# A change to a kernel

A Trainium2 kernel in raw Bass. Each change is traced through the code before it is run; then its result is given, and at the end why.

## The inputs

From the reference program:

~~~python
kernel_name = 'mk_prb_d4_jaxref_r8_d48a6e'
~~~

The reference program's inputs, by name, type and shape:

~~~text
L0_attn_x: float32 [4, 512, 128]
L0_attn_Wq: float32 [128, 128]
L0_attn_Wk: float32 [128, 128]
L0_attn_Wv: float32 [128, 128]
L0_attn_Wo: float32 [128, 128]
L0_attn_W_down_kv: float32 [128, 32]
L0_attn_W_up_k: float32 [32, 128]
L0_attn_W_up_v: float32 [32, 128]
L0_ffn_U1: float32 [128, 32]
L0_ffn_V1: float32 [32, 512]
L0_ffn_b1: float32 [512]
L0_ffn_U2: float32 [512, 32]
L0_ffn_V2: float32 [32, 128]
L0_ffn_b2: float32 [128]
L1_attn_u: float32 [128]
L1_attn_W: float32 [384, 128]
L1_attn_b: float32 [384]
L1_attn_gamma: float32 [128]
L1_attn_beta: float32 [128]
L1_ffn_w_gate: float32 [352, 128]
L1_ffn_w_up: float32 [352, 128]
L1_ffn_w_down: float32 [128, 352]
L2_attn_basis_q: float32 [32, 128]
L2_attn_phase_q: float32 [128, 32]
L2_attn_amp_q: float32 [128, 32]
L2_attn_basis_k: float32 [32, 128]
L2_attn_phase_k: float32 [128, 32]
L2_attn_amp_k: float32 [128, 32]
L2_attn_basis_v: float32 [32, 128]
L2_attn_phase_v: float32 [128, 32]
L2_attn_amp_v: float32 [128, 32]
L2_attn_basis_o: float32 [32, 128]
L2_attn_phase_o: float32 [128, 32]
L2_attn_amp_o: float32 [128, 32]
L2_ffn_router_w: float32 [128, 32]
L2_ffn_w_gate: float32 [32, 128, 96]
L2_ffn_w_up: float32 [32, 128, 96]
L2_ffn_w_down: float32 [32, 96, 128]
L2_ffn_sh_gate: float32 [128, 256]
L2_ffn_sh_up: float32 [128, 256]
L2_ffn_sh_down: float32 [256, 128]
L2_ffn_sh_gate_w: float32 [128, 1]
L3_attn_wq: float32 [128, 128]
L3_attn_bq: float32 [128]
L3_attn_wk: float32 [128, 128]
L3_attn_bk: float32 [128]
L3_attn_wv: float32 [128, 128]
L3_attn_bv: float32 [128]
L3_attn_wo: float32 [128, 128]
L3_attn_bo: float32 [128]
L3_attn_rot_cos: float32 [512, 4]
L3_attn_rot_sin: float32 [512, 4]
L3_ffn_Wg: float32 [128, 16]
L3_ffn_W1: float32 [16, 128, 256]
L3_ffn_b1: float32 [16, 256]
L3_ffn_W11: float32 [16, 128, 256]
L3_ffn_b11: float32 [16, 256]
L3_ffn_W2: float32 [16, 256, 128]
L3_ffn_b2: float32 [16, 128]
L3_ffn_Ws1: float32 [128, 512]
L3_ffn_bs1: float32 [512]
L3_ffn_Ws11: float32 [128, 512]
L3_ffn_bs11: float32 [512]
L3_ffn_Ws2: float32 [512, 128]
L3_ffn_bs2: float32 [128]
~~~

## The kernel

This version passes the check below. Parts that the changes do not touch are left out, as marked.

~~~python
import numpy as np
from contextlib import ExitStack
import concourse.bass as bass
from concourse import mybir
F32 = mybir.dt.float32
BF16 = mybir.dt.bfloat16
I32 = mybir.dt.int32
ALU = mybir.AluOpType
ACT = mybir.ActivationFunctionType
AX = mybir.AxisListType
NB, S, D = 4, 512, 128
NT = NB * S // 128
# ... lines 13 to 19 left out
        self.value, self.after = 0, {}
    def up(self, *event):
        self.value += self.by
        self.after[event] = self.value
        return self.sem, self.by
    def mark(self, *event):
        self.after[event] = self.value
class Engine:
    def __init__(self, e, dry=False):
        self.e, self.dry, self.passed = e, dry, {}
    def wait_ge(self, signal, *event):
        value = signal.after.get(event, 0) if self.dry else signal.after[event]
        if value > self.passed.get(signal, 0):
            self.passed[signal] = value
            self.e.wait_ge(signal.sem, value)
    def wait_last(self, signal):
        if signal.value > self.passed.get(signal, 0):
            self.passed[signal] = signal.value
            self.e.wait_ge(signal.sem, signal.value)
# ... lines 39 to 44 left out
def build(nc, ctx, T, out):
    def sb(name, shape, dt=F32):
        return ctx.enter_context(nc.sbuf_tensor(name, shape, dt))
    signals = []
    def signal(name, by=1):
        signals.append(Signal(ctx.enter_context(nc.semaphore(name)), by))
# ... lines 51 to 81 left out
    sd = sb("sd", [128, NT])
    rs = sb("rs", [128, NT])
# ... lines 84 to 93 left out
    bank = [PS[:, i, :] for i in range(8)]
# ... lines 95 to 111 left out
    xd = [dram(f"xd{i}", (n * 128, 128)) for i, n in enumerate((NT2, NT3))]
    yd = [dram(f"yd{i}", (n * 128, 128)) for i, n in enumerate((NT2, NT3))]
# ... lines 114 to 136 left out
    XMs.append(QK[:, 0, :].rearrange("p (n d) -> p n d", n=4))
# ... lines 138 to 197 left out
    W1, W1F, W2A, W2, W3A, W3 = loads("w1"), loads("w1f"), loads("w2a"), loads("w2"), loads("w3a"), loads("w3")
    W2S, W3S = loads("w2s"), loads("w3s")
    B3, SEL, B2IN, B2UP, B2DN, B3UP, B3DN = (loads(n) for n in ("b3", "sel", "b2in", "b2up", "b2dn", "b3up", "b3dn"))
    SPLIT_OUT = [loads(f"split{i}") for i in range(2)]
    STACK = [loads(f"stack{i}") for i in range(4)]
    MAXROW = [loads(f"maxrow{i}") for i in range(2)]
# ... lines 204 to 210 left out
    LN, XT_V, CLIP, ROWMAX, MISC_V, PARTS_V, FIN, XW = (signal("dve_" + n) for n in ("ln", "xt", "clip", "rowmax", "misc", "parts", "fin", "x"))
    FF_V, GATE_V, SCAN, CARRY, ROUTE, GATED, YO_V, COMB = (signal("dve_" + n) for n in ("ff", "gate", "scan", "carry", "route", "gated", "yo", "comb"))
    SQ, XT_A, EXP, EVAC, MISC_A, FF_A, GATE_A, TANH, ROUTE_A = (signal("act_" + n) for n in ("sqrt", "xt", "exp", "evac", "misc", "ff", "gate", "tanh", "route"))
    STEP_H, XG_A, HT_A = signal("act_step"), signal("act_xg"), signal("act_ht")
    SET, PARTS_P, BIAS_P, NEGMAX = signal("pool_set"), signal("pool_parts"), signal("pool_bias"), signal("pool_negmax")
    TURN0 = 3
    VALUES0 = {(g, kt): 4 * g + 4 + TURN0 + min(kt, 2) if g < 15 else 67 for g in range(16) for kt in range(4)}
# ... lines 218 to 236 stand in the diff
        todo = {}
        if layer == 0:
            for g in range(16):
                n = VALUES0[g, 3]
                todo.setdefault(n, []).append(("out4", g))
                todo.setdefault(n + 1, []).append(("divide", g))
                if g % 4 == 3:
                    for i, name in enumerate(("otok", "proj", "add")):
                        todo.setdefault(n + 2 + i, []).append((name, g // 4))
            for b in range(1, 4):
# ... lines 247 to 269 stand in the diff
        return PC[:, (4 * k + j + 256 * (layer - 2)) % 12, :]
    def at(layer, k):
        return (layer, k) if k >= 0 else (layer - 1, k + 64)
    def group(layer, g):
        return (layer, g) if g >= 0 else (layer - 1, g + 16)
    early = early3()
    prep_steps = {0: 5, 2: 4, 3: 4}
    side = {layer: beside(layer) for layer in (0, 2, 3)}
# ... lines 278 to 281 left out
    def expert_steps(lx):
        nsh, G, ni = len(shared[lx]), groups[lx], items[lx]
        steps = [[("hidden", 0)], [("gated", 0)]]
        for i in range(ni):
            r = G * (i - nsh + 4)
            steps.append(([("rows", r)] if r >= 0 and r % 2 == 0 and r < ntiles[lx] else []) + [("hturned", i)])
            steps.append([("hidden", i + 1)] if i + 1 < ni else [])
            steps.append(([("gated", i + 1)] if i + 1 < ni else []) + ([("turned", i + 2)] if nsh <= i + 2 < ni else []))
            steps.append([("down", i)])
        steps += [[] for _ in range(10)]
        pairs = 16 * topk[lx]
        for i in range(pairs + 6):
            steps.append(([("combine", i - 6)] if i >= 6 else []) + ([("gather", i)] if i < pairs else []))
            steps += [[]] if lx or i < 22 else [[], []]
        return steps
    def spread(steps, first, rate):
        slots, credit, at = {}, 0.0, 0
        for n in range(first, STEPS):
            for i in range(4):
                credit += rate
                while credit >= 1.0:
                    credit -= 1.0
                    slots.setdefault((n, i), []).extend(steps[at] if at < len(steps) else [])
                    at += 1
        return slots, [t for s in steps[at:] for t in s]
# ... lines 307 to 324 stand in the diff
    def place(t, *tasks):
        between.setdefault(t, []).extend(tasks)
    for i in range(6):
        for s_ in range(10):
            place(10 * i + s_, ("w", i, s_))
# ... lines 330 to 369 left out
    def pe_program(pe):
# ... lines 371 to 375 left out
        def turned(bk, sources):
            for j, s in enumerate(sources):
                ins = e.transpose(bank[bk][0:s.shape[-1], j * 128:j * 128 + s.shape[0]], s, ident[0:s.shape[0], 0:s.shape[0]])
            return ins
        def mm(o, l, r, first=True, last=True):
            return e.matmul(o, l, r, start=first, stop=last)
        def to_features(layer, which=range(4)):
# ... lines 383 to 391 left out
            pe.wait_ge(LN, "out", 3, 4 * b + 3)
            turned(bk, [XN[:, 4 * b + j, :] for j in range(4)]).then_inc(*XT_P.up(3, b))
            free[bk] = [(XT_A if b % 2 else XT_V, 3, b)]
        def early3(name, b, *more):
            if name == "features":
# ... lines 397 to 402 stand in the diff
                turned(2, [W4[:, i, :] for i in range(4)]).then_inc(*MISC.up("w3"))
                free[2] = [(MISC_V, "w3")]
        def wait_xt(layer, b):
            pe.wait_ge(XT_A if b % 2 else XT_V, layer, b)
        def prep0_first():
# ... lines 408 to 444 left out
        def prep2(b, i):
# ... lines 446 to 455 left out
                mm(bank[2], wT2[32:64, :], resT[32:64, :]).then_inc(*MISC.up("k", 2, b))
                free[2] = [(MISC_A, "k", 2, b)]
            else:
                for j in range(4):
                    ins = mm(bank[2][:, 128 * j:128 * j + 128], resT[64:96, 128 * j:128 * j + 128], wT2[64:96, :])
                ins.then_inc(*MISC.up("v", 2, b))
                free[2] = [(MISC_V, "v", 2, b)]
        def prep3(b, i):
            bk = 2 if b else (3, 4, 2, 2)[i]
            claim(bk)
            if i < 2:
                wait_xt(3, b)
                pe.wait_ge(MISC_V, "rope")
                pe.wait_ge(SET, "ones")
                mm(bank[bk], wr3[:, i, :], XT[:, bs(b)], True, False)
                for h in (0, 256):
                    ins = mm(bank[bk][:, h:h + 256], br3[:, 128 * i:128 * i + 128], ones[:, :], False, h > 0)
                ins.then_inc(*MISC.up("qk"[i], 3, b))
                free[bk] = [(MISC_A, "qk"[i], 3, b)]
            elif i == 3:
                for j in range(4):
                    o = bank[bk][:, 128 * j:128 * j + 128]
                    mm(o, XT[:, 512 * b + 128 * j:512 * b + 128 * j + 128], wT3[:, 0, :], True, False)
                    ins = mm(o, ones[:, 0:128], brow[:, 256:384], False, True)
                ins.then_inc(*MISC.up("v", 3, b))
                free[bk] = [(MISC_V, "v", 3, b), (MISC_A, "v", 3, b)]
# ... lines 482 to 485 left out
            turned(bk, [fin[:, 128 * j:128 * j + 128] for j in range(4)]).then_inc(*MISC.up("x", layer, b))
            free[bk] = [(XW, "x", layer, b)]
        def aside(layer, task):
            name, g, *more = task
# ... lines 490 to 495 stand in the diff
                turned(bk, [OT4[:, 128 * j:128 * j + 128] for j in range(4)]).then_inc(*MISC.up("out", layer, g))
                free[bk] = [(MISC_V, "out", layer, g)]
            elif name == "otok":
                claim(bk)
                turned(bk, [Otok[:, j, :] for j in range(4)]).then_inc(*MISC.up("otok", layer, g))
                free[bk] = [(MISC_A, "otf", layer, g)]
            elif name == "proj":
                claim(bk)
                if layer == 0:
                    pe.wait_ge(CONST, "all")
                    ins = mm(bank[bk], W4[:, 3, :], OTf[:, :])
                    free[bk] = [(FIN, 0, g)]
                elif layer == 2:
                    ins = mm(bank[bk][0:32, :], baT2[:, 96:128], OTf[:, :])
                    free[bk] = [(MISC_V, "lat", g)]
                else:
                    ins = mm(bank[bk], wT3[:, 1, :], OTf[:, :])
                    free[bk] = [(MISC_A, "fin", 3, g)]
                ins.then_inc(*MISC.up("proj", layer, g))
            elif name == "proj2":
                claim(bk)
                mm(bank[bk], woT2[:, :], lat).then_inc(*MISC.up("proj2", g))
                free[bk] = [(MISC_A, "fin", 2, g)]
            elif name == "add":
                back_to_x(layer, g)
            elif name == "maxrow":
                claim(bk)
                pe.wait_ge(ROWMAX, "split", layer, g)
                pe.wait_ge(SET, "identb")
                e.transpose(bank[bk].bitcast(BF16)[0:48, 0:128], ms[:, g % 2, :], identb[:, :]).then_inc(*MISC.up("maxrow", layer, g))
                free[bk] = [(MISC_A, "maxrow", layer, g)]
        def value0(g, kt):
# ... lines 528 to 535 left out
            if kt == 3:
                ins.then_inc(*VALUE.up(0, g))
                free[bk] = [(MISC_A, "out4", 0, g)]
        def value(layer, k):
# ... lines 540 to 550 left out
            if kt == 3:
                free[7] = [(MISC_A, "out4", layer, g)]
# ... lines 553 to 594 left out
        def attention0():
            for n in range(64 + 10):
# ... lines 597 to 622 left out
                for task in side[0].get(n, ()):
                    aside(0, task)
        def logits(lx, layer, half):
            w, ncol, bk = (rw, wg3)[lx], (33, 16)[lx], 3 + half
# ... lines 627 to 630 left out
            for n in range(8):
                ins = mm(bank[bk][:, 33 * n:33 * n + ncol], XT[:, 1024 * half + 128 * n:1024 * half + 128 * n + 128], w)
            ins.then_inc(*MISC.up("logits", layer, half))
            free[bk] = [(ROUTE, "logits", lx, half)]
# ... lines 635 to 646 left out
        def expert_step(lx, task):
# ... lines 648 to 678 left out
            elif name == "turned":
# ... lines 680 to 682 left out
                for g in range(G):
                    r = G * (i - nsh) + g
                    if not pe.dry:
                        v = nc.values_load(TE[0:1, r:r + 1], engines=[mybir.EngineType.PE], min_val=0, max_val=nexps[lx] - 1,
                                           skip_runtime_bounds_check_because="a count of experts, cut to the last one on the chip")
# ... lines 688 to 729 left out
        def step(layer, n, i):
            lx, k, at_ = layer - 2, n - LAG, 4 * n + i - ROUTE_LATE[layer]
# ... lines 732 to 745 left out
            if i == 2 and 1 <= k <= 64:
                value(layer, k - 1)
            if at_ in LOGITS:
                logits(lx, layer, LOGITS.index(at_))
            if at_ == RANK_AT:
# ... lines 751 to 760 stand in the diff
        to_features(0, (1, 2, 3))
        feed0_out()
        attention0()
        MISC.mark("end0")
        def tokens1(b):
# ... lines 766 to 831 left out
        for t in range(S):
            for task in between.get(t, ()):
# ... lines 834 to 837 left out
        for i in range(4):
            prep2(0, i)
        both(step, beside_step, early3, expert_step)
    def dve_program(dve):
# ... lines 842 to 844 left out
        def norm(layer, source, target, ready):
# ... lines 846 to 853 left out
            e.tensor_scalar(sd[:, :], mv[:, :, 1], 1e-5, None, ALU.add).then_inc(*LN.up("var", layer))
            dve.wait_ge(SQ, layer)
            e.reciprocal(rs[:, :], sd[:, :]).then_inc(*LN.up())
            dve.wait_last(LN)
        def scaled(n, source, target, *event):
            e.tensor_scalar(target[:, n, :], source[:, n, :], mv[:, n, 0:1], rs[:, n:n + 1], ALU.subtract, ALU.mult).then_inc(*LN.up(*event))
        def x_last(n):
            if n in written:
                dve.wait_ge(XW, *written[n])
        def to_features(layer, which=(0, 2)):
# ... lines 864 to 870 stand in the diff
                dve.wait_ge(SET, "v9")
            if layer < 3:
                e.tensor_copy(V9[:, b % 2, :, :, 0:8], bank[bk].rearrange("p (a h d) -> p a h d", a=4, d=8)).then_inc(*MISC_V.up("v", layer, b))
# ... lines 874 to 881 stand in the diff
            if i == 0:
                dve.wait_ge(MISC_A, "k", layer, 0)
                if layer == 3:
                    dve.wait_ge(SPLIT_OUT[1], 2, 3)
                e.tensor_copy(parts[:, 0, :, :], QK[:, :, :]).then_inc(*PARTS_V.up())
# ... lines 887 to 894 left out
        def back_to_x(layer, b):
# ... lines 896 to 898 left out
                written[n] = ("x", layer, b)
            xv = X[:, 4 * b:4 * b + 4, :].rearrange("p n d -> p (n d)")
            e.tensor_tensor(xv, bank[SIDE[layer]], xv, ALU.add).then_inc(*XW.up("x", layer, b))
        def aside(layer, task):
            name, g, *more = task
# ... lines 904 to 909 stand in the diff
                dve.wait_ge(MISC, "out", layer, g)
                dve.wait_last(MISC_V)
                if layer == 2 and g == 0:
                    dve.wait_ge(ZERO, "all")
                e.reciprocal(rl[:, :, :], v[:, :, :, 8]).then_inc(*MISC_V.up())
                dve.wait_last(MISC_V)
                if hg == 0 and (layer == 3 or g >= 4):
                    last = group(layer, g - 1)
                    dve.wait_ge(MISC, "otok", last[0], last[1] // 4)
# ... lines 919 to 922 left out
            elif name == "proj" and layer == 0:
                dve.wait_ge(MISC, "proj", 0, g)
# ... lines 925 to 930 left out
                e.tensor_tensor(fin[:, :], bank[7], YT[:, bs(g)], ALU.add).then_inc(*FIN.up(0, g))
            elif name == "proj" and layer == 2:
                dve.wait_ge(MISC, "proj", 2, g)
                if g:
                    dve.wait_ge(MISC, "proj2", g - 1)
                e.tensor_copy(lat, bank[2][0:32, :]).then_inc(*MISC_V.up("lat", g))
            elif name == "add":
                back_to_x(layer, g)
            elif name == "max":
                m, k = nmx[:, (g + layer - 2) % 3, :], ms[:, g % 2, :]
                dve.wait_last(ROWMAX)
                if layer == 3 or g >= 2:
                    dve.wait_ge(MISC, "maxrow", *group(layer, g - 2))
# ... lines 944 to 949 left out
                e.tensor_tensor(k[:, 32:48], mr[:, :], k[:, 16:32], ALU.subtract).then_inc(*ROWMAX.up("split", layer, g))
        def stats1(source, tiles, name):
            for n in tiles:
                e.bn_stats(st[:, n, :], source(n)).then_inc(*LN.up())
            dve.wait_last(LN)
            for n in tiles:
                e.bn_aggr(mv[:, n, :], st[:, n, :]).then_inc(*LN.up())
            dve.wait_last(LN)
            t = slice(tiles[0], tiles[-1] + 1)
            e.tensor_scalar(sd[:, t], mv[:, t, 1], 1e-5, None, ALU.add).then_inc(*LN.up("var", name, tiles[0]))
        def scaled1(source, target, tiles, name, out):
            t = slice(tiles[0], tiles[-1] + 1)
            dve.wait_ge(SQ, name, tiles[0])
            e.reciprocal(rs[:, t], sd[:, t]).then_inc(*LN.up())
            dve.wait_last(LN)
            for n in tiles:
                e.tensor_scalar(target(n), source(n), mv[:, n, 0:1], rs[:, n:n + 1], ALU.subtract, ALU.mult).then_inc(*LN.up(out, n))
        def tokens1(tiles):
            dve.wait_last(XW)
            stats1(lambda n: X[:, n, :], tiles, 1)
            yield
            dve.wait_last(FIN)
            scaled1(lambda n: X[:, n, :], lambda n: XN[:, n, :], tiles, 1, "out1")
            yield
            dve.wait_last(LN)
            stats1(lambda n: XN[:, n, :], tiles, "1b")
            yield
            dve.wait_ge(SPLIT_OUT[1], 0, 3)
            scaled1(lambda n: XN[:, n, :], lambda n: XMs[n // 4][:, n % 4, :], tiles, "1b", "out2")
            yield
        def attention0():
            ahead = tokens1(range(0, 12))
            dve.wait_ge(DECAY, "all")
            for n in range(64 + 10):
# ... lines 984 to 996 left out
                for task in side[0].get(n, ()):
                    aside(0, task)
        quarter = [0, 0]
        def routing(lx, layer):
# ... lines 1001 to 1006 left out
            def up(*event):
                return ROUTE.up(*event)
# ... lines 1009 to 1042 left out
            for n in range(16):
                dve.wait_last(ROUTE)
                e.tensor_tensor(mc[:, ne * (n + 1):ne * (n + 2)], mc[:, ne * n:ne * (n + 1)], mb[:, ne * n:ne * (n + 1)], ALU.add).then_inc(*up("counts", lx))
# ... lines 1046 to 1050 left out
            e.tensor_scalar(til, bank[4][:, 0:ne], 1.0 / 128.0, 0.49609375, ALU.mult, ALU.add).then_inc(*up("count", lx))
            yield
            dve.wait_last(ROUTE)
            e.tensor_scalar(til, til, MAGIC, None, ALU.add).then_inc(*up())
# ... lines 1055 to 1061 left out
            e.tensor_tensor_scan(inc, on_, til, 0.0, ALU.mult, ALU.add).then_inc(*up())
# ... lines 1063 to 1067 left out
            e.tensor_scalar(bas_, bas_, 128.0, 1.0, ALU.mult, ALU.add).then_inc(*up())
# ... lines 1069 to 1071 left out
            e.tensor_tensor(vs, bank[3][:, 0:16 * ne].rearrange("p (n e) -> p n e", e=ne), bas_.unsqueeze(1).broadcast_to([128, 16, ne]), ALU.add).then_inc(*up("rank", lx))
# ... lines 1073 to 1082 left out
            e.tensor_scalar(eqk, V8[:, :, 0:k], -1.0, None, ALU.add).then_inc(*up())
# ... lines 1084 to 1092 left out
            e.tensor_reduce(EQ[0:1, 0:ntile], cm, AX.X, ALU.add).then_inc(*up())
# ... lines 1094 to 1105 left out
            e.tensor_reduce(sd[:, :], ev, AX.X, ALU.add).then_inc(*up())
            yield
            dve.wait_last(ROUTE)
            e.reciprocal(rs[:, :], sd[:, :]).then_inc(*up())
            yield
            dve.wait_last(ROUTE)
            e.tensor_tensor(ev, ev, rs[:, :].unsqueeze(2).broadcast_to([128, 16, ne]), ALU.mult).then_inc(*up())
            yield
            eq = EQ[:, 0:16 * ne].rearrange("p (n e) -> p n e", e=ne)
            for j in range(k):
# ... lines 1116 to 1122 left out
                e.tensor_reduce(WJ[:, :, j], eq, AX.X, ALU.add).then_inc(*up())
                yield
            if ncol > ne:
                dve.wait_ge(ROUTE_A, "gate")
                e.tensor_scalar(SG[:, :], E[:, :, ne], 0.25, 0.25, ALU.mult, ALU.add).then_inc(*up())
# ... lines 1128 to 1131 left out
        def expert_step(lx, task):
            name = task[0]
            nsh, G, f = len(shared[lx]), groups[lx], ffs[lx]
            if name == "gated":
# ... lines 1136 to 1141 left out
                e.scalar_tensor_tensor(out=hb, in0=hb, scalar=1.0, in1=v[:, :, 0, :], op0=ALU.add, op1=ALU.mult).then_inc(*GATED.up())
                dve.wait_last(GATED)
                e.tensor_tensor(hb, hb, v[:, :, 1, :], ALU.mult).then_inc(*GATED.up(lx, i))
            elif name == "down":
# ... lines 1146 to 1148 left out
                if i < nsh:
# ... lines 1150 to 1152 left out
                    e.scalar_tensor_tensor(out=X[:, n, :], in0=o[:, 0:128], scalar=0.5 if lx else SG[:, n:n + 1], in1=X[:, n, :],
                                           op0=ALU.mult, op1=ALU.add).then_inc(*XW.up("shared", lx, i))
# ... lines 1155 to 1159 left out
            elif name == "combine":
# ... lines 1161 to 1165 left out
                e.scalar_tensor_tensor(out=X[:, n, :], in0=XG[:, i % 6 // 2, i % 2, :], scalar=WJ[:, n, j:j + 1], in1=X[:, n, :],
                                       op0=ALU.mult, op1=ALU.add).then_inc(*XW.up("routed", lx, i))
                written[n] = ("routed", lx, i)
        route = [routing(0, 2), routing(1, 3)]
        def step(layer, n, i):
            lx = layer - 2
            if n < 64:
                g, c = n // 4, 4 * (n % 4) + i
                if c == 0 and (lx or g >= 3):
                    dve.wait_ge(ROWMAX, "split", *group(layer, g - 3))
                dve.wait_ge(SCORE, layer, "max", n, i)
                e.tensor_reduce(nmx[:, (g + lx) % 3, c:c + 1], bank[(6, 0)[i % 2]], AX.X, ALU.max, negate=True).then_inc(*ROWMAX.up(layer, n, i))
            quarter[lx] = 4 * n + i - ROUTE_LATE[layer]
            if quarter[lx] >= ROUTE_FROM:
                for _ in range(3):
# ... lines 1181 to 1190 stand in the diff
            t4 = rtm[0:np_, 0:128].rearrange("p (g j) -> p g j", j=4)
            cb = rc[0:np_, :].unsqueeze(1).broadcast_to([np_, 32, 4])
            sb_ = rsn[0:np_, :].unsqueeze(1).broadcast_to([np_, 32, 4])
            re, im = s4[:, :, :, 0], s4[:, :, :, 1]
            dve.wait_last(MISC_V)
# ... lines 1196 to 1203 left out
            e.tensor_tensor(d4[:, :, :, 1], d4[:, :, :, 1], t4, ALU.add).then_inc(*MISC_V.up(*event))
        def early3(name, b, *more):
            tiles = range(4 * b, 4 * b + 4)
            t = slice(4 * b, 4 * b + 4)
            if name == "w3":
                dve.wait_ge(MISC, "w3")
                e.tensor_copy(w3t, bank[2][:, 0:256]).then_inc(*MISC_V.up())
                e.tensor_copy(wT[:, 256:512], bank[2][:, 256:512]).then_inc(*MISC_V.up("w3"))
            elif name == "rope":
                dve.wait_ge(W3A, "all")
                if b == 0:
                    rope(wT[:, 0:256], w3t, 128)
# ... lines 1216 to 1225 stand in the diff
                dve.wait_last(LN)
                e.tensor_scalar(sd[:, t], mv[:, t, 1], 1e-5, None, ALU.add).then_inc(*LN.up("var", 3, b))
# ... lines 1228 to 1236 stand in the diff
                    dve.wait_ge(XT_P, 3, b)
# ... lines 1238 to 1245 stand in the diff
            dve.wait_last(LN)
            for n in tiles:
                e.bn_aggr(mv[:, n, :], st[:, n, :]).then_inc(*LN.up())
            dve.wait_last(LN)
            t = slice(tiles[0], tiles[-1] + 1)
            e.tensor_scalar(sd[:, t], mv[:, t, 1], 1e-5, None, ALU.add).then_inc(*LN.up("var", 0, tiles[0]))
        def scaled0(tiles):
            t = slice(tiles[0], tiles[-1] + 1)
            dve.wait_ge(SQ, 0, tiles[0])
            e.reciprocal(rs[:, t], sd[:, t]).then_inc(*LN.up())
            dve.wait_last(LN)
            for n in tiles:
                scaled(n, X, XN, "out", 0, n)
# ... lines 1259 to 1270 left out
        e.tensor_tensor(W4[:, 1, :], W4[:, 1, :], W4[:, 2, :], ALU.add).then_inc(*MISC_V.up("wkv"))
# ... lines 1272 to 1278 left out
        values(0, 0)
# ... lines 1280 to 1288 left out
        e.tensor_scalar(YT[:, bs(0)], bank[6], b2c, None, ALU.add).then_inc(*FF_V.up("out", 0))
        attention0()
        CLIP.mark("end0")
        def features1(b):
            dve.wait_ge(XT_P, 1, b)
            e.tensor_scalar(XT[:, bs(b)], bank[4 + b], gam, bet, ALU.mult, ALU.add).then_inc(*XT_V.up(1, b))
        def gates1(b):
            dve.wait_ge(GATE_P, b, 0)
            e.tensor_scalar(D1[:, 0:511, b, 3], bank[0][:, 1:512], bl1[:, 0:1], -1.0, ALU.add, ALU.mult).then_inc(*GATE_V.up())
            e.tensor_scalar(a0[:, b:b + 1], bank[0][:, 0:1], bl1[:, 0:1], None, ALU.add).then_inc(*GATE_V.up(b, 0))
            dve.wait_ge(GATE_A, b, 1)
            e.tensor_scalar(D0[:, :, b, 2], sg[0], -0.5, -0.5, ALU.mult, ALU.add).then_inc(*GATE_V.up(b, 1))
            dve.wait_ge(GATE_A, b, 2)
            e.tensor_scalar(D0[:, 0:511, b, 3], sg[1][:, 1:512], 1.0, hu1, ALU.add, ALU.mult).then_inc(*GATE_V.up(b, 2))
        last = tokens1(range(12, 16))
        next(last)
        dve.wait_ge(W1, "all")
        e.tensor_scalar(hb1, bl1, 0.5, None, ALU.mult).then_inc(*GATE_V.up("half"))
        e.tensor_scalar(hu1, uu, -0.5, None, ALU.mult).then_inc(*GATE_V.up())
        features1(0)
        next(last)
        next(last)
        features1(1)
        next(last)
# ... lines 1313 to 1319 left out
        def quant(s, ngrp, dst, src, *event):
            v, m, am_, ri = qv[:, 0:16 * ngrp], qm[:, 0:16 * ngrp], qsc[:, 0:ngrp], qsc[:, ngrp:2 * ngrp]
            s3, v3, d3 = (x.rearrange("p (g k) -> p g k", k=16) for x in (src, v, dst))
# ... lines 1323 to 1327 left out
            elif s == 2:
                ins = e.reciprocal(ri, am_)
# ... lines 1330 to 1337 left out
            elif s == 7:
                ins = e.tensor_tensor(v, v, m, ALU.add)
# ... lines 1340 to 1348 left out
        def wave(s):
            dve.wait_last(FF_V)
            if s == 0:
                dve.wait_ge(W2A, "all")
                ins = e.tensor_scalar(nn, ph, 1.0 / two_pi, MAGIC, ALU.mult, ALU.add)
            elif s == 1:
                ins = e.tensor_scalar(nn, nn, MAGIC, None, ALU.subtract)
            elif s in (2, 3, 4):
                ins = e.scalar_tensor_tensor(out=rr, in0=nn, scalar=-(c1, c2, c3)[s - 2], in1=ph if s == 2 else rr, op0=ALU.mult, op1=ALU.add)
# ... lines 1358 to 1362 left out
            elif s == 8:
                ins = e.tensor_scalar(nn, nn, -2.0, 1.0, ALU.mult, ALU.add)
# ... lines 1365 to 1367 left out
        def feed1(task):
# ... lines 1369 to 1382 left out
            elif name == "h":
                n, s = task[1:]
                u = n % 2
                if s == 0:
                    dve.wait_ge(FF_A, "tanh", n)
                    e.scalar_tensor_tensor(out=hs[:, u, :], in0=hs[:, u, :], scalar=1.0, in1=bank[u][:, 0:352],
                                           op0=ALU.add, op1=ALU.mult).then_inc(*FF_V.up("h", n, 0))
# ... lines 1390 to 1401 left out
        for t in range(S):
# ... lines 1403 to 1408 left out
            for task in between.get(t, ()):
# ... lines 1410 to 1420 left out
        for n in range(NT):
            scaled(n, X, XN, "out", 2, n)
        to_features(2)
        for i in range(4):
            split(2, i)
        values(2, 0)
        both(step, beside_step, early3, expert_step)
        XW.mark("end")
    def act_program(act):
        e = act.e
        def root(layer):
            act.wait_ge(LN, "var", layer)
            e.sqrt(sd[:, :], sd[:, :]).then_inc(*SQ.up(layer))
# ... lines 1434 to 1442 left out
        def prep0(b, i):
            src = bank[7] if b else bank[(1, 0, 2, 3)[i]]
            if i == 0:
# ... lines 1446 to 1448 left out
                e.mul(QK[:, 0, :], src, sc).then_inc(*MISC_A.up("q", 0, b))
            elif i == 1:
                act.wait_ge(MISC, "kv", b)
                e.copy(R[:, :], src).then_inc(*MISC_A.up("kv", b))
            elif i == 2:
                act.wait_ge(MISC, "lat", b)
                e.copy(lat, src[0:32, :]).then_inc(*MISC_A.up("lat", b))
            elif i == 3:
                act.wait_ge(MISC, "k", 0, b)
                e.copy(QK[:, 1, :], src).then_inc(*MISC_A.up("k", 0, b))
        def prep2(b, i):
# ... lines 1460 to 1462 left out
            elif i == 1:
                act.wait_ge(MISC, "q", 2, b)
                wait_parts(2, b - 1)
                e.mul(QK[:, 0, :], bank[2], DH ** -0.5).then_inc(*MISC_A.up("q", 2, b))
            elif i == 2:
# ... lines 1468 to 1490 stand in the diff
                    act.wait_ge(MISC, "out", *group(layer, g - 1))
                e.copy(OT4[:, :], bank[(6 if g < 15 else 3) if layer == 0 else 7]).then_inc(*MISC_A.up("out4", layer, g))
            elif name == "otok":
                act.wait_ge(MISC, "otok", layer, g)
                if g:
                    act.wait_ge(MISC, "proj", layer, g - 1)
                elif layer == 3:
                    act.wait_ge(MISC, "proj", 2, 3)
                if layer == 0 and g == 0:
                    act.wait_ge(SET, "trib")
                src = bank[SIDE[layer]]
                if layer < 3:
                    ins = e.copy(OTf[:, :], src)
                else:
                    ins = e.copy(OTf[:, :].rearrange("p (t g) -> p g t", g=16), src.rearrange("p (g t) -> p g t", g=16))
                ins.then_inc(*MISC_A.up("otf", layer, g))
            elif (name == "proj" and layer == 3) or name == "proj2":
                act.wait_ge(MISC, name, *((layer, g) if layer == 3 else (g,)))
                if g:
                    act.wait_ge(MISC, "x", layer, g - 1)
                elif layer == 3:
                    act.wait_ge(MISC, "x", 2, 3)
                e.copy(fin[:, :], bank[2]).then_inc(*MISC_A.up("fin", layer, g))
            elif name == "maxrow":
                act.wait_ge(MISC, "maxrow", layer, g)
                if g >= 2 or layer == 3:
                    act.wait_ge(MAXROW[g % 2], *group(layer, g - 2))
                e.copy(mT[:, g % 2, :], bank[2].bitcast(BF16)[0:48, 0:128]).then_inc(*MISC_A.up("maxrow", layer, g))
                act.wait_ge(MISC_A, "maxrow", layer, g)
                e.dma_start(stk[72:75, g % 4, 0, :, :].rearrange("p h (a t) -> p (h a) t", a=4),
                            mT[:, g % 2, :]).then_inc(*MAXROW[g % 2].up(layer, g))
        def root1(name, tiles):
            act.wait_ge(LN, "var", name, tiles[0])
            t = slice(tiles[0], tiles[-1] + 1)
            e.sqrt(sd[:, t], sd[:, t]).then_inc(*SQ.up(name, tiles[0]))
        def attention0():
            for n in range(64 + 10):
# ... lines 1528 to 1548 left out
                for task in side[0].get(n, ()):
                    aside(0, task)
# ... lines 1551 to 1577 left out
        def step(layer, n, i):
            lx, k, at_ = layer - 2, n - LAG, 4 * n + i - ROUTE_LATE[layer]
            if 0 <= k < 64:
                if i == 0 and (k >= 3 or lx):
                    last = at(layer, k - 3)
                    act.wait_ge(VALUE, last[0], last[1] // 4, last[1] % 4)
                act.wait_ge(SCORE, layer, "w", k, i)
                e.activation(chunk(layer, k, i), bank[(1, 5)[i % 2]], ACT.Exp).then_inc(*EXP.up(layer, k, i))
            if at_ == GATE_AT and lx == 0:
                act.wait_ge(ROUTE, "gate")
                e.activation(E[:, :, 32], E[:, :, 32], ACT.Tanh, scale=0.5).then_inc(*ROUTE_A.up("gate"))
            if at_ == EXP_AT:
                act.wait_ge(ROUTE, "shifted", lx)
# ... lines 1591 to 1602 stand in the diff
            elif name == "features":
                if b % 2:
                    act.wait_ge(XT_P, 3, b)
# ... lines 1606 to 1611 stand in the diff
            if i == 5:
                act.wait_last(FF_A)
                e.activation(Hb[:, :, :].rearrange("p c k -> p (c k)"), Hb[:, :, :].rearrange("p c k -> p (c k)"), ACT.Gelu_apprx_tanh).then_inc(*FF_A.up("hid", b))
            elif i == 0:
                act.wait_ge(FF_P, "low", b)
# ... lines 1617 to 1629 left out
        def root0(tiles):
            act.wait_ge(LN, "var", 0, tiles[0])
            t = slice(tiles[0], tiles[-1] + 1)
            e.sqrt(sd[:, t], sd[:, t]).then_inc(*SQ.up(0, tiles[0]))
# ... lines 1634 to 1648 left out
        act.wait_ge(GATE_V, "half")
# ... lines 1650 to 1700 left out
        for t in range(S):
# ... lines 1702 to 1705 left out
            for task in between.get(t, ()):
# ... lines 1707 to 1710 left out
        for i in range(4):
            prep2(0, i)
        both(step, beside_step, early3, expert_step)
    def pool_program(pool):
# ... lines 1715 to 1749 left out
        def biases():
# ... lines 1751 to 1761 left out
            e.tensor_tensor(BFu, BFu, BFu, ALU.add).then_inc(*BIAS_P.up())
# ... lines 1763 to 1770 left out
        def step(layer, n, i):
            at_ = 4 * n + i - ROUTE_LATE[layer] - SCATTER_FROM
            if at_ >= 0:
                for s_ in range(3 * at_ // 2, 3 * (at_ + 1) // 2):
                    if s_ < 16 * topk[layer - 2]:
# ... lines 1776 to 1783 stand in the diff
            if n == 8 and layer == 2:
                biases()
        e.memset(Vs[:, :, :, :], 0.0).then_inc(*SET.up("vs"))
        pool.wait_ge(SET, "vs")
        e.memset(V9[:, :, :, :, 8], 1.0).then_inc(*SET.up("v9"))
# ... lines 1789 to 1811 left out
        e.memset(Otok[:, :, :], 0.0).then_inc(*SET.up("otok"))
        e.memset(ones, 1.0).then_inc(*SET.up("ones"))
        both(step, beside_step, lambda *task: None, expert_step)
    def sp_program(sp):
        e = sp.e
        def split_out(layer, b, which=range(16)):
            if layer or b:
                sp.wait_ge(PARTS_P if b else PARTS_V, layer, b)
            d = scr[layer, b]
            if layer == 0 and b == 0:
                for w in range(2):
                    sp.wait_ge(PARTS_V, *((0, 0) if w else ("q", 0)))
                    for c in range(3):
                        e.dma_start(d[:, c, w, :, :].rearrange("d h t -> h d t"), parts[:, c, w, :]).then_inc(*SPLIT_OUT[0].up(0, 0))
            elif layer < 3:
                for c in range(3):
                    for w in range(2):
                        e.dma_start(d[:, c, w, :, :].rearrange("d h t -> h d t"), parts[:, c, w, :]).then_inc(*SPLIT_OUT[b % 2].up(layer, b))
            else:
                for g in which:
                    e.dma_start(d[:, :, :, :, 32 * g:32 * g + 32].rearrange("d c w h t -> d (c w h) t"),
                                parts[8 * g:8 * g + 8, :, :, :].rearrange("p c w (h t) -> p (c w h) t", t=32)).then_inc(*SPLIT_OUT[b % 2].up(layer, b))
        def stack(layer, g):
# ... lines 1835 to 1838 left out
            elif layer == 3 or g >= 4:
                last = at(layer, 4 * g - 13)
                sp.wait_ge(SCORE, last[0], "w", last[1], 3)
            for r in range(3):
                src = scr[layer, b][:, :, :, 4 * u:4 * u + 4, :].rearrange("d p w h t -> p w d (h t)")
                e.dma_start(stk[24 * r:24 * r + 24, u, 0, :, :].rearrange("p h t -> p (h t)"),
                            src[r, 0, :, :].unsqueeze(0).broadcast_to([3, 8, 2048])).then_inc(*STACK[u].up(layer, g))
                e.dma_start(stk[24 * r:24 * r + 24, u, 1, :, :].rearrange("p h t -> p (h t)"), src[:, 1, :, :]).then_inc(*STACK[u].up(layer, g))
# ... lines 1847 to 1849 left out
        def attention0():
            for n in range(64):
                if n % 4 == 0 and n // 4 + 1 < 16:
                    stack(0, n // 4 + 1)
                if n % 16 == 10 and n < 48:
                    split_out(0, n // 16 + 1)
        def step(layer, n, i):
            lx = layer - 2
            if i == 0:
                if n % 4 == 0 and n // 4 + 1 < 16:
                    stack(layer, n // 4 + 1)
                if layer == 2 and n % 16 == 8 and n < 48:
                    split_out(2, n // 16 + 1)
                if layer == 3 and n % 16 in (8, 9, 10, 11) and n < 48:
                    q = n % 16 - 8
                    split_out(3, n // 16 + 1, range(4 * q, 4 * q + 4))
                if layer == 2 and n == 1:
                    third_layer()
                if layer == 2 and n == 10:
                    bias_parts()
# ... lines 1870 to 1881 stand in the diff
                return
            if i == 0:
                sp.wait_ge(ROUTE, "done", lx)
                if lx == 0:
                    sp.wait_ge(BIAS_P, "all")
# ... lines 1887 to 1913 left out
        def third_layer():
            for i, n in enumerate("qkvo"):
                e.dma_start(W4[:, i, :], T["L3_attn_w" + n]).then_inc(*W3A.up())
            for i, n in enumerate("qkv"):
# ... lines 1918 to 1921 left out
            for c, n in enumerate(("1", "11")):
# ... lines 1923 to 1973 left out
        split_out(0, 0)
# ... lines 1975 to 1997 left out
        for i, n in enumerate("qkv"):
            e.dma_start(bas[32 * i:32 * i + 32, 0, :], T["L2_attn_basis_" + n]).then_inc(*W2A.up())
        e.dma_start(bas[0:32, 1, :], T["L2_attn_basis_o"]).then_inc(*W2A.up())
        for i, n in enumerate("qkvo"):
            e.dma_start(ph[:, 32 * i:32 * i + 32], T["L2_attn_phase_" + n]).then_inc(*W2A.up())
            e.dma_start(am[:, 32 * i:32 * i + 32], T["L2_attn_amp_" + n]).then_inc(*W2A.up("all"))
        sp.wait_ge(SET, "otok")
# ... lines 2005 to 2011 left out
        split_out(2, 0)
        stack(2, 0)
        both(step, beside_step, lambda *task: None, expert_step)
# ... lines 2015 to 2072 left out
~~~

## The check

Each version is built for the chip and then run in the instruction-level simulator with its race detector on. The run must end, and the outputs must be finite and agree with the reference within bounds. A version can fail by a data race, a semaphore race, a deadlock, NaN or inf, wrong values, a read of memory that it has not written, or a refusal by the build. The simulator fills memory that was never written with NaN and refuses most reads of bytes that still belong to an earlier tile.

## Change 1, to the kernel above

~~~diff
--- before.py
+++ after.py
@@ -218,19 +218,20 @@
     PREP0 = (1, 2, 4, 5, 13)
     FEED0 = {2 + 21 * (b - 1) + at: (b, i) for b in range(1, 4) for i, at in enumerate((0, 3, 5, 7, 9, 12, 15, 18))}
     LAG, STEPS, LEAD = 6, 64 + 8 + 6, 64
-    READY3 = (53, 59, 66, 77)
+    READY3 = (208, 231, 255, 295)
     FEATURES3 = (2, 2, 3, 4)
-    SPLIT3 = READY3[0] + 6
+    SPLIT3 = READY3[0] + 16
     def early3():
-        todo = {29: [("w3", 0)], 31: [("rope", 0)], 32: [("rope", 1)]}
-        for b, n in enumerate(READY3):
-            for i, name in enumerate(("stats", "scaled", "features")):
-                todo.setdefault(n + i, []).append((name, b))
-        n = READY3[0] + 3
-        todo.setdefault(n, []).extend([("prep", 0, 0), ("prep", 0, 1)])
+        todo = {116: [("w3", 0)], 124: [("rope", 0)], 128: [("rope", 1)]}
+        for b, q in enumerate(READY3):
+            for i, name, half in ((0, "stats", 0), (1, "stats", 1), (2, "var", 0), (4, "scaled", 0), (5, "scaled", 1), (7, "features", 0)):
+                todo.setdefault(q + i, []).append((name, b, half))
+        q = READY3[0]
+        for i in range(2):
+            todo.setdefault(q + 8 + i, []).append(("prep", 0, i))
         for i in range(4):
-            todo.setdefault(n + 1 + i // 2, []).append(("split", i))
-        todo.setdefault(n + 1, []).append(("prep", 0, 3))
+            todo.setdefault(q + 11 + i, []).append(("split", i))
+            todo.setdefault(q + 11 + i, []).append(("values", 0, i))
         return todo
     def beside(layer):
         lag = LAG
@@ -247,23 +248,25 @@
                 for i, n in enumerate(PREP0):
                     todo.setdefault(16 * (b - 1) + n, []).append(("prep", b, i))
             return todo
+        def slot(n, i, *task):
+            todo.setdefault((n, i), []).append(task)
         for g in range(16):
             n = 4 * g + 4 + lag
-            todo.setdefault(n, []).insert(0, ("out4", g))
-            todo.setdefault(n + 1, []).insert(0, ("divide", g))
+            slot(4 * g + 3, 3, "max", g)
+            slot(4 * g + 4, 1, "maxrow", g)
+            slot(n, 3, "out4", g)
+            slot(n + 1, 1, "divide", g)
             if g % 4 == 3:
-                last = ("otok", "proj", "add") if layer != 2 else ("otok", "proj", "proj2", "add")
-                for i, name in enumerate(last):
-                    todo.setdefault(n + 2 + i, []).append((name, g // 4))
-        for g in range(16):
-            todo.setdefault(4 * g + 3, []).append(("max", g))
-            todo.setdefault(4 * g + 4, []).append(("maxrow", g))
+                slot(n + 1, 3, "otok", g // 4)
+                slot(n + 2, 2, "proj", g // 4)
+                if layer == 2:
+                    slot(n + 3, 0, "proj2", g // 4)
+                slot(n + 3, 2, "add", g // 4)
         for b in range(1, 4):
-            for i in range(prep_steps[layer]):
-                n = 16 * (b - 1) + 1 + i
-                if i == prep_steps[layer] - 1:
-                    n = 16 * (b - 1) + 1 + lag
-                todo.setdefault(n, []).append(("prep", b, i))
+            for i in range(prep_steps[layer] - 1):
+                slot(16 * (b - 1) + 1 + i, 2, "prep", b, i)
+            for i in range(4 if layer == 3 else 1):
+                slot(16 * (b - 1) + 13, i, "values", b, i)
         return todo
     SIDE = {0: 7, 1: 7, 2: 2, 3: 2}
     def chunk(layer, k, j):
@@ -307,18 +310,17 @@
     plan = {2: spread(expert_steps(0), 14, 2.05), 3: spread(expert_steps(1), 27, 2.25)}
     assert not plan[2][1]
     LOGITS, ROUTE_FROM, GATE_AT, EXP_AT, RANK_AT, RANK_DONE, SCATTER_FROM, LOAD_FROM = (0, 2), 3, 4, 18, 24, 26, 37, 45
-    ROUTE_LATE = {2: 0, 3: 4 * (READY3[3] + 3 - LEAD)}
+    ROUTE_LATE = {2: 0, 3: READY3[3] + 8 - 4 * LEAD}
     def both(step, beside_step, early_step, rest):
         for n in range(LEAD + STEPS):
             now = [(layer, m) for layer, m in ((2, n), (3, n - LEAD)) if 0 <= m < STEPS]
             for i in range(4):
                 for layer, m in now:
                     step(layer, m, i)
-            for first in (True, False):
                 for layer, m in now:
-                    beside_step(layer, m, first)
-            for task in early.get(n, ()):
-                early_step(*task)
+                    beside_step(layer, m, i)
+                for task in early.get(4 * n + i, ()):
+                    early_step(*task)
         for task in plan[3][1]:
             rest(1, task)
     between = {}
@@ -397,6 +399,8 @@
                 features3(b)
             elif name == "prep":
                 prep3(0, *more)
+            elif name == "values" and more[0] == 0:
+                prep3(0, 3)
             elif name == "w3":
                 claim(2)
                 pe.wait_ge(W3A, "all")
@@ -490,6 +494,9 @@
             bk = 2 if layer else 7
             if name == "prep":
                 (prep0, None, prep2, prep3)[layer](g, *more)
+            elif name == "values":
+                if more[0] == 0:
+                    (prep2, prep3)[layer - 2](g, 3)
             elif name == "divide":
                 claim(bk)
                 pe.wait_ge(MISC_A, "out4", layer, g)
@@ -751,10 +758,9 @@
                 ranks(lx, layer)
             for task in plan[layer][0].get((n, i), ()):
                 expert_step(lx, task)
-        def beside_step(layer, n, first):
-            for task in side[layer].get(n, ()):
-                if first == (task[0] == "out4"):
-                    aside(layer, task)
+        def beside_step(layer, n, i):
+            for task in side[layer].get((n, i), ()):
+                aside(layer, task)
         to_features(0, (0,))
         prep0_first()
         feed0()
@@ -864,7 +870,7 @@
             for i in which:
                 dve.wait_ge(XT_P, layer, i)
                 e.tensor_copy(XT[:, 512 * i:512 * i + 512], bank[4 + i]).then_inc(*XT_V.up(layer, i))
-        def values(layer, b):
+        def values(layer, b, part=0):
             bk = 2 if layer else 7
             dve.wait_ge(MISC, "v", layer, b)
             if layer == 0:
@@ -874,8 +880,8 @@
                 return
             v7 = bank[bk].rearrange("p (a k g d) -> p a k g d", a=4, k=4, g=4)
             vo = V9[:, b % 2, :, :, :].rearrange("p k (a r) s -> p a k r s", r=4)
-            for r in (1, 3):
-                for g in range(4):
+            for r in (1, 3)[part // 2:part // 2 + 1]:
+                for g in (2 * (part % 2), 2 * (part % 2) + 1):
                     ins = e.tensor_copy(vo[32 * g:32 * g + 32, :, :, r, 0:8], v7[32 * r:32 * r + 32, :, :, g, :])
                     ins.then_inc(*MISC_V.up("v", layer, b))
         def split(layer, i):
@@ -904,6 +910,8 @@
             if name == "prep":
                 if more[0] == prep_steps[layer] - 1:
                     values(layer, g)
+            elif name == "values":
+                values(layer, g, *more)
             elif name == "divide":
                 hg = g % 4
                 v = bank[SIDE[layer]].rearrange("p (a h s) -> p a h s", a=4, s=32)
@@ -1181,10 +1189,9 @@
                     next(route[lx], None)
             for task in plan[layer][0].get((n, i), ()):
                 expert_step(lx, task)
-        def beside_step(layer, n, first):
-            for task in side[layer].get(n, ()):
-                if first == (task[0] == "out4"):
-                    aside(layer, task)
+        def beside_step(layer, n, i):
+            for task in side[layer].get((n, i), ()):
+                aside(layer, task)
         def rope(dst, src, np_, *event):
             s4 = src.rearrange("p (g j r) -> p g j r", j=4, r=2)
             d4 = dst.rearrange("p (g j r) -> p g j r", j=4, r=2)
@@ -1216,10 +1223,10 @@
                 else:
                     rope(br3, brow[:, 0:256], 1, "rope")
             elif name == "stats":
-                for n in tiles:
+                for n in tiles[2 * more[0]:2 * more[0] + 2]:
                     x_last(n)
-                for n in tiles:
                     e.bn_stats(st[:, n, :], X[:, n, :]).then_inc(*LN.up())
+            elif name == "var":
                 dve.wait_last(LN)
                 for n in tiles:
                     e.bn_aggr(mv[:, n, :], st[:, n, :]).then_inc(*LN.up())
@@ -1228,9 +1235,10 @@
             elif name == "scaled":
                 dve.wait_ge(SQ, 3, b)
                 dve.wait_ge(SCAT, 0, "all")
-                e.reciprocal(rs[:, t], sd[:, t]).then_inc(*LN.up())
-                dve.wait_last(LN)
-                for n in tiles:
+                if more[0] == 0:
+                    e.reciprocal(rs[:, t], sd[:, t]).then_inc(*LN.up())
+                    dve.wait_last(LN)
+                for n in tiles[2 * more[0]:2 * more[0] + 2]:
                     scaled(n, X, XN, "out", 3, n)
             elif name == "features":
                 if b % 2 == 0:
@@ -1238,8 +1246,8 @@
                     e.tensor_copy(XT[:, bs(b)], bank[FEATURES3[b]]).then_inc(*XT_V.up(3, b))
             elif name == "split":
                 split(3, b)
-            elif name == "prep" and more[0] == 3:
-                values(3, 0)
+            elif name == "values":
+                values(3, 0, *more)
         def stats0(tiles):
             for n in tiles:
                 e.bn_stats(st[:, n, :], X[:, n, :]).then_inc(*LN.up())
@@ -1468,23 +1476,26 @@
                 act.wait_ge(MISC, "k", 2, b)
                 e.copy(QK[:, 1, :], bank[2]).then_inc(*MISC_A.up("k", 2, b))
         def prep3(b, i):
-            src = bank[2 if b else (3, 4, 2, 2)[i]]
+            src = bank[2 if b or i > 1 else 3 + i]
             if i < 2:
                 act.wait_ge(MISC, "qk"[i], 3, b)
                 wait_parts(3, b - 1)
                 e.mul(QK[:, i, :], src, 1.0 if i else 1.0 / float(np.float32(np.sqrt(8)))).then_inc(*MISC_A.up("qk"[i], 3, b))
-            elif i == 3:
+            else:
                 act.wait_ge(MISC, "v", 3, b)
+                part = i - 3
                 v7 = src.rearrange("p (a k g d) -> p a k g d", a=4, k=4, g=4)
                 vo = V9[:, b % 2, :, :, :].rearrange("p k (a r) s -> p a k r s", r=4)
-                for r in (0, 2):
-                    for g in range(4):
+                for r in (0, 2)[part // 2:part // 2 + 1]:
+                    for g in (2 * (part % 2), 2 * (part % 2) + 1):
                         ins = e.copy(vo[32 * g:32 * g + 32, :, :, r, 0:8], v7[32 * r:32 * r + 32, :, :, g, :])
                         ins.then_inc(*MISC_A.up("v", 3, b))
         def aside(layer, task):
             name, g, *more = task
             if name == "prep":
                 (prep0, None, prep2, prep3)[layer](g, *more)
+            elif name == "values" and layer == 3:
+                prep3(g, 3 + more[0])
             elif name == "out4":
                 act.wait_ge(VALUE, *((layer, g, 3) if layer else (0, g)))
                 if g or layer == 3:
@@ -1591,12 +1602,11 @@
                 e.activation(E[:, :, 0:nexps[lx]], L[:, :, 0:nexps[lx]], ACT.Exp).then_inc(*ROUTE_A.up("exp", lx))
             for task in plan[layer][0].get((n, i), ()):
                 expert_step(lx, task)
-        def beside_step(layer, n, first):
-            for task in side[layer].get(n, ()):
-                if first == (task[0] == "out4"):
-                    aside(layer, task)
+        def beside_step(layer, n, i):
+            for task in side[layer].get((n, i), ()):
+                aside(layer, task)
         def early3(name, b, *more):
-            if name == "stats":
+            if name == "var":
                 act.wait_ge(LN, "var", 3, b)
                 t = slice(4 * b, 4 * b + 4)
                 e.sqrt(sd[:, t], sd[:, t]).then_inc(*SQ.up(3, b))
@@ -1606,6 +1616,8 @@
                     e.copy(XT[:, bs(b)], bank[FEATURES3[b]]).then_inc(*XT_A.up(3, b))
             elif name == "prep":
                 prep3(0, *more)
+            elif name == "values":
+                prep3(0, 3 + more[0])
         L = LG[:, 0:16 * 40].rearrange("p (n e) -> p n e", n=16)
         E = LG[:, 640:640 + 16 * 36].rearrange("p (n e) -> p n e", n=16)
         def feed0_beside(b, i):
@@ -1776,8 +1788,8 @@
                         scatter(layer - 2, s_)
             for task in plan[layer][0].get((n, i), ()):
                 expert_step(layer - 2, task)
-        def beside_step(layer, n, first):
-            if first:
+        def beside_step(layer, n, i):
+            if i < 3:
                 return
             if n % 16 in (3, 4, 5, 6) and n < 48:
                 part_of(layer, n // 16 + 1, n % 16 - 3)
@@ -1870,12 +1882,11 @@
             weights(lx, 4 * n + i - ROUTE_LATE[layer] - LOAD_FROM)
             for task in plan[layer][0].get((n, i), ()):
                 expert_step(lx, task)
-        def beside_step(layer, n, first):
-            if first:
-                return
-            if layer == 2 and 0 <= n - SPLIT3 < 4:
-                split_out(3, 0, range(4 * (n - SPLIT3), 4 * (n - SPLIT3) + 4))
-                if n == SPLIT3 + 3:
+        def beside_step(layer, n, i):
+            q = 4 * n + i - SPLIT3
+            if layer == 2 and 0 <= q < 8:
+                split_out(3, 0, range(2 * q, 2 * q + 2))
+                if q == 7:
                     stack(3, 0)
         def weights(lx, i):
             if i < 0:
~~~

### Trace

1. Hunks in order.
- `READY3`, `SPLIT3` and `early3` now count quarter-steps, split "stats"/"scaled" into halves, and spread "values" over four quarters.
- `beside` keys tasks by `(n, i)`, including four "values" parts for layer 3 at `16(b-1)+13`.
- `ROUTE_LATE[3]` goes from 64 to 295+8-256 = 47.
- `both` runs step, beside and early in every quarter.
- PE gets "values", which runs `prep3(0, 3)` or `prep2`/`prep3(g, 3)` on bank 2 at part 0 only.
- DVE `values` takes `part` and copies two of its eight blocks from bank 2 to `V9`. ACT `prep3` does likewise.
- DVE "stats", "var" and "scaled" touch `st`, `mv`, `sd`, `rs` and `XN`. ACT takes its root at "var".
- Pool acts at i = 3. SP sends two `g` per quarter from quarter 224.

2. Block selection in `values`. `(1, 3)[part // 2:part // 2 + 1]` gives r = 1, 1, 3, 3 for parts 0 to 3. `(2 * (part % 2), 2 * (part % 2) + 1)` gives g = 0,1 / 2,3 / 0,1 / 2,3. All eight blocks are covered once. ACT gets r = 0, 0, 2, 2 from `part = i - 3` in the same way. Layer 2 passes part 0 and returns inside the `layer < 3` branch after one copy, so it is complete. The regions are the old ones.

3. Statistics. "stats" halves are tiles 4b, 4b+1 and 4b+2, 4b+3. Each has its `x_last(n)` before its `bn_stats`. "var" opens with `dve.wait_last(LN)`, which covers both halves. ACT takes the root at q+2, in the same quarter as DVE's increment of `("var", 3, b)`. "scaled" waits `SQ, 3, b`. The reciprocal runs in half 0 with `wait_last(LN)`, and half 1 reads `rs` later on the same engine after that wait. PE waits `LN, "out", 3, 4b+3`, which half 1 produces at q+5, before "features" at q+7. This is ordered.

4. Are the final combines of each block issued before its stats? The item counts are in left-out lines, so the exact quarter cannot be formed from the page. The last attention add is printed: g = 15 gives n = 70 and "add" at (73, 2), quarter 294. Block 3 starts at 295. Block 2 (g = 11) adds at (57, 2) = 230, before 255. These adds are in time.

5. Layer 2 and 3 side tasks, in quarters. "max" at (4g+3, 3) comes after that quarter's `tensor_reduce`. "maxrow" is at (4g+4, 1). The last `value(layer, k - 1)` of group g falls at n = 4g+10, i = 2, and "out4" is at (4g+10, 3), so ACT's wait on VALUE is met by an instruction already in PE order. "divide" is at (4g+11, 1), and "otok" at (4g+11, 3) for g%4 = 3.

6. "values" now holds bank 2 over four quarters. Who else claims bank 2 in between? PE fills it at part 0: `ins.then_inc(*MISC.up("v", 3, b))` and `free[bk] = [(MISC_V, "v", 3, b), (MISC_A, "v", 3, b)]`. Every copy does `MISC_V.up("v", layer, b)`, and `up` overwrites `after[event]`, so the event stands for the last copy, which is in part 3. The next `claim(2)` therefore needs DVE and ACT to have reached part 3.

7. Layer 3 beside, b = 1, 2, 3: n = 13, 29, 45. Bank 2 tasks there: "divide" has n = 3 mod 4, "maxrow" n = 0 mod 4, "prep" n = 1, 2, 3 mod 16, "otok" n = 7 mod 16, "proj" n = 8 mod 16, "add" n = 9 mod 16. None fall at 13 mod 16. Layer 3's m = 13 is layer 2's m = 77, past its last task at 73, and early work ends at 302, below 308. These three placements are clean.

8. The early one, b = 0: q = 208, so "values" parts fall at 219, 220, 221, 222, that is (54, 3), (55, 0), (55, 1), (55, 2). Layer 2 is then at m = n. "divide" with g = 11: `n = 4 * g + 4 + lag` = 44+4+6 = 54, and `slot(n + 1, 1, "divide", g)` is (55, 1) = quarter 221. That lies between part 1 and part 3, and `bk = 2 if layer else 7` gives bank 2.

9. Follow PE. At 219, after "out4" of g = 11, early runs `prep3(0, 3)`, filling bank 2 and setting free[2] to the two final "v" events. At 220 nothing is added for bank 2. At 221 beside runs "divide": `claim(bk)` on bank 2. The body of `claim` is left out; its role is to wait for the listed `free` events, and those name copies of part 3. PE stops there until DVE and ACT finish part 3.

10. Follow DVE. Part 0 runs at 219 and part 1 at 220. At 221 `both` calls `beside_step` before the `early` loop, so "divide" comes first: `dve.wait_ge(MISC, "out", layer, g)` with (2, 11). The only increment with that event is the one on `turned(bk, ...)` in PE's "divide", behind the stopped claim. DVE's parts 2 and 3 lie after this wait in its instruction stream.

11. Could something release either? MISC is raised only by PE at these points, and PE is in order in its program, so no later MISC increment can substitute. MISC_V parts 2 and 3 are DVE instructions behind the wait. Could PE have passed the MISC_V value earlier? `passed` can hold only values waited for, and this is a count DVE has not reached. ACT's own parts could supply only the MISC_A half. The cycle is PE on MISC_V "v" and DVE on MISC "out".

12. Was this cycle in the earlier form? There, "prep" 3 and all DVE copies stood in one task, so no bank 2 task fell between fill and last copy. The spread creates it.

13. SP: `split_out` at 224 to 231 and `stack(3, 0)` at 231 wait on PARTS_V and SCORE (2, "w", 51, 3), issued around step 57. Those come later than the stop.

14. `ROUTE_LATE[3]` = 47 puts the first logits at quarter 303, after "features" of block 3 at 302. The order is kept.

15. Weighing: steps 8 to 11 give a cycle that does not depend on timing. It follows from two in-order programs at quarter 221, before any layer 3 output. Everything else checked closes or is met later. The forecast is a hang, with PE at the bank 2 claim of "divide" g = 11 and DVE at its wait for that transpose.

Verdict before the run: it deadlocks (chance of passing: 4 in 100).

### Result

The version deadlocked.

~~~text
DeadlockException: Deadlock detected!
simulate(): machine quiescent with 12 timeline(s) still parked — deadlock:
  Core 0: DVE waits for PE, PE waits for DVE.
  Core 0: DVE is stuck at I-16643 (EventSemaphore, just before kernel.py:922): pe_misc (Sem150) is 109 and must be >= 110. PE I-6377 (Matmult, kernel.py:380) would add 1, but comes 4 instructions after I-6373, where PE is stuck; 72 more instructions would add to it.
  Core 0: PE is stuck at I-6373 (EventSemaphore, just before kernel.py:380): dve_misc (Sem161) is 164 and must be >= 173. DVE I-16644 (Reciprocal, kernel.py:922) would add 1, but comes 1 instruction after I-16643, where DVE is stuck; 134 more instructions would add to it.
  Core 0: PL is stuck at I-23898 (RegisterMove, just before kernel.py:1753): dve_x (Sem164) is 52 and must be >= 53. DVE I-16664 (Tenso
~~~

## Trying a fix

Steps 8 to 11 found it: PE lacks `dve_misc` 173 (part 3), DVE lacks `pe_misc` 110 ("divide", g = 11). Quarters 231 to 234 hold no other bank 2 task. Likewise ACT's `else:` makes layer 3's prep 2 wait for "v", filled ten steps later. The message is cut in Pool's line.

~~~diff
--- before.py
+++ after.py
@@ -232,5 +232,5 @@
         for i in range(4):
             todo.setdefault(q + 11 + i, []).append(("split", i))
-            todo.setdefault(q + 11 + i, []).append(("values", 0, i))
+            todo.setdefault(q + 23 + i, []).append(("values", 0, i))
         return todo
     def beside(layer):
@@ -1482,5 +1482,5 @@
                 wait_parts(3, b - 1)
                 e.mul(QK[:, i, :], src, 1.0 if i else 1.0 / float(np.float32(np.sqrt(8)))).then_inc(*MISC_A.up("qk"[i], 3, b))
-            else:
+            elif i >= 3:
                 act.wait_ge(MISC, "v", 3, b)
                 part = i - 3
~~~

Bank 2 is claimed by "add" at 230, then "divide" at 237, so all four parts fit between. The fill stays behind the last read of `V9` half 0 at 218 and ahead of layer 3's first value at 286. Restoring the test on i makes prep 2 empty on ACT again. The main risk is left-out code: an expert task on bank 2, or a combine issued after the stats at 208. Chance of passing: 77 in 100.

The patched version deadlocked.

~~~text
DeadlockException: Deadlock detected!
simulate(): machine quiescent with 9 timeline(s) still parked — deadlock:
  Core 0: PE waits for DVE, DVE waits for PE.
  Core 0: PE is stuck at I-8514 (EventSemaphore, just before kernel.py:693): dve_misc (Sem161) is 258 and must be >= 264. DVE I-17926 (TensorCopy, kernel.py:885) would add 1, but comes 2 instructions after I-17924, where DVE is stuck; 40 more instructions would add to it.
  Core 0: DVE is stuck at I-17924 (EventSemaphore, just before kernel.py:1167): pe_down (Sem156) is 104 and must be >= 105. PE I-8537 (Matmult, kernel.py:383) would add 1, but comes 7 instructions after I-8514, where PE is stuck; 39 more instructions would add to it.
[cut]
~~~

### A second try, on top of the first

The first fault is gone, as is the wait of prep 2; another that they hid shows. `dve_misc` 258 is six copies short of 264. Counting 5 increments per "divide" (likely, from 164 to 173 earlier), 258 is part 0 of layer 3's b = 3, quarter 180. PE, just before line 693, stands in an expert "turned", which likely claims bank 2 there, while DVE waits for `pe_down` 105, raised behind it; parts 1 to 3 follow that wait. The line `slot(16 * (b - 1) + 13, i, "values", b, i)` set this off: the experts' steps start at n = 27 and run in each quarter before the side tasks. A repair has to end b = 3's copies in the quarter of their fill. Blocks 1 and 2 got through and keep their spread. The message is cut after DVE's line.

~~~diff
--- before.py
+++ after.py
@@ -267,5 +267,5 @@
                 slot(16 * (b - 1) + 1 + i, 2, "prep", b, i)
             for i in range(4 if layer == 3 else 1):
-                slot(16 * (b - 1) + 13, i, "values", b, i)
+                slot(16 * (b - 1) + 13, i if b < 3 else 0, "values", b, i)
         return todo
     SIDE = {0: 7, 1: 7, 2: 2, 3: 2}
~~~

At quarter 180 PE fills bank 2, and DVE and ACT issue every copy before their expert tasks of 181, so a later claim names only earlier instructions. "divide" already works so beside the experts. The blocks and counts stay the same. No other task of several quarters on bank 2 follows. What remains is a race or a late combine that the two deadlocks hid, since neither run reached the output comparison. Chance of passing: 82 in 100.

The patched version passed the check.

The run confirms the patched version in the simulator, not on a chip. The patch cures the last deadlock and gives up the spread for block 3 only. That a repair "has to" end those copies in the quarter of their fill was too strict: they may end later, as long as DVE and ACT each reach their last one without a wait that depends, directly or through other engines, on something that PE raises behind its next claim of the bank. No run tested ACT's `elif i >= 3` alone. "Quarters 231 to 234 hold no other bank 2 task" counted printed tasks only; that "turned" claims bank 2 is a guess at left-out lines. Block 2's parts, quarters 116 to 119, also follow the experts' start at 108 and deserve the same look.

## Why change 1 failed

The rule comes from the code and the messages. A bank whose `free` entry names the last of several copies must not be claimed again on PE before the copying engine has issued that last copy, if that engine has in between a wait for something PE raises behind the claim. This holds for side tasks and for expert tasks, which run earlier in each quarter. Earlier, one task held all the DVE copies, so neither kind could fall between.

The second fault of the change is of another kind: an index that still reaches a branch widened to `else` waits for an event that its own slot does not produce.

A chip would hang too, since these are semaphore waits that nothing can satisfy, which the Trainium skill's hang page lists as a cause.

The trace in hindsight. Steps 8 to 11 hold and decided the verdict. Step 9 rested on the left-out body of `claim`; the printed wait for 173 settles that doubt. Step 4's item counts and part of step 13's `stack` were unseen too.

Step 7 called the three layer 3 placements clean after listing side tasks only. By the count in the second try, block 3's was not: an expert task, whose claim stands in left-out lines, likely took bank 2 between the parts. "Everything else checked closes or is met later" in step 15 was therefore too wide.

The trace also missed that layer 3 still places ("prep", b, 2), which ACT's `else:` sends to the wait for "v". Its part is -1, so the slice is empty and only the wait is left. ACT would likely stall there with PE waiting on ACT's exponentials. No run showed this, because the first try mended it before layer 3 was reached.

To carry over. When one task's copies out of a PSUM bank are spread over several slots, list every task that claims that bank between the fill and the last copy, in each engine's issue order and from every schedule that shares the slots, and check that the copying engine has, before its last copy, no wait that depends, directly or through other engines, on something that PE raises behind such a claim. That wait may stand in another task than the claim: in the second deadlock PE stood in "turned", while DVE waited for `pe_down`. Also check every index that still reaches a branch widened to `else`.
